# A change to a kernel

A Trainium2 kernel in raw Bass. Each change is traced through the code before it is run; then its result is given, and at the end why.

## The inputs

From the reference program:

~~~python
kernel_name = 'mk_cond_seq_d1_seqx_r4_96e6b1'
~~~

The reference program's inputs, by name, type and shape:

~~~text
x: float32 [8, 512, 256]
cond_1024: float32 [8, 256]
L0_cond_Wc: float32 [256, 1536]
L0_cond_bc: float32 [1536]
L0_cond_Wq: float32 [256, 256]
L0_cond_bq: float32 [256]
L0_cond_Wk: float32 [256, 256]
L0_cond_bk: float32 [256]
L0_cond_Wv: float32 [256, 256]
L0_cond_bv: float32 [256]
L0_cond_Wo: float32 [256, 256]
L0_cond_bo: float32 [256]
L0_cond_W1: float32 [256, 1024]
L0_cond_b1: float32 [1024]
L0_cond_W2: float32 [1024, 256]
L0_cond_b2: float32 [256]
~~~

## The kernel

This version passes the check below. Parts that the changes do not touch are left out, as marked.

~~~python
# ... lines 1 to 3 stand in the diff
F32 = mybir.dt.float32
F32R = mybir.dt.float32r
BF16 = mybir.dt.bfloat16
ALU = mybir.AluOpType
ACT = mybir.ActivationFunctionType
AXX = mybir.AxisListType.X
NB, S, H = 8, 512, 256
NH, DH = 16, 16
MLP = 4 * H
P = 128
KC = H // P
TT = S // P
JT = MLP // P
NSLOT = 6
PART_SLOTS = (((0, 1, 3), (3, 2, 2), (4, 1, 1)), ((2, 1, 3), (1, 4, 2), (0, 1, 1)))
MROW = NSLOT * DH
KROWS = MROW + 2
G = 4
NG = NH // G
STEPS = NG * TT
# ... lines 24 to 38 stand in the diff
def dit_block(nc, x, c, Wc, bc, Wq, bq, Wk, bk, Wv, bv, Wo, bo, W1, b1, W2, b2, out,
              c6_scr, parts_scr, y_scr, r_scr):
    with ExitStack() as ctx:
        def sb(name, shape, dt=F32):
            return ctx.enter_context(nc.sbuf_tensor(name, shape, dt))
        def sem(name):
            return ctx.enter_context(nc.semaphore(name))
        ps = ctx.enter_context(nc.psum_tensor("ps", [P, 8, 512], F32))
# ... lines 47 to 55 left out
        ident = sb("ident", [P, P])
# ... lines 57 to 59 left out
        xa = sb("xa", [P, TT, H])
# ... lines 61 to 69 left out
        qst = [sb(f"qst{n}", [P, NH, S], BF16) for n in (0, 1)]
        kst = [sb(f"kst{n}", [P, NH, S], BF16) for n in (0, 1)]
        stage = qst[1][:].rearrange("p h s -> p (h s)").bitcast(F32).rearrange("p (n f) -> p n f", n=2)
# ... lines 73 to 76 left out
        mx = sb("mx", [P, TT, NH])
        mrow = sb("mrow", [NH, 2, S], BF16)
# ... lines 79 to 92 left out
        x1 = sb("x1", [P, TT, H])
# ... lines 94 to 97 left out
        c_loaded, bc_loaded, bias_loaded = sem("c_loaded"), sem("bc_loaded"), sem("bias_loaded")
        wc_loaded = [sem("wc_loaded_first"), sem("wc_loaded_rest")]
        wqkvo_loaded, wmlp_loaded = [sem(f"wqkvo_loaded_{n}") for n in ("qk", "vo")], sem("wmlp_loaded")
        w_split, mlp_split = sem("w_split"), sem("mlp_split")
        c6_written, warm_set = sem("c6_written"), sem("warm_set")
        const_set, ident_set, krows_set = sem("const_set"), sem("ident_set"), sem("krows_set")
# ... lines 104 to 110 stand in the diff
        stat_done = [sem(f"stat_done{n}") for n in (1, 2)]
        rstd_done = [sem(f"rstd_done{n}") for n in (1, 2)]
# ... lines 113 to 122 left out
        parts_written = [sem(f"parts_written_{w}{m}") for w in "qk" for m in range(KC)]
# ... lines 124 to 126 left out
        s_done = sem("s_done")
        max_done = sem("max_done")
# ... lines 129 to 135 stand in the diff
        y_evac = sem("y_evac")
        y_written = [sem(f"y_written{n}") for n in (0, 1)]
# ... lines 138 to 168 left out
        def runs(i, lag):
            return not isinstance(i, int) or 0 <= i + lag < NB
        def later(i, lag, n):
            return not isinstance(i, int) or i + lag >= n
        def final(b):
            return isinstance(b, int) and b == NB - 1
        def z_of(n, b):
            return rb if n == 1 and final(b) else z[n]
        def zh_of(n, b):
            return zh[0] if final(b) else zh[n]
# ... lines 179 to 192 stand in the diff
        @block.sync
        def _(sp):
            sp.dma_start(stage[0:NB, 1, 0:H], c).then_inc(c_loaded, 16)
            sp.dma_start(xa[:], x[0].rearrange("(t p) f -> p t f", p=P)).then_inc(xa_loaded, 16)
            for k in range(KC):
                sp.dma_start(wc_half[k][:, 0:2 * H], Wc[k * P:(k + 1) * P, 0:2 * H]).then_inc(wc_loaded[0], 16)
            sp.dma_start(stage[0:NB, 1, 256:256 + 6 * H], bc.rearrange("(o f) -> o f", o=1).broadcast_to([NB, 6 * H]))\
                .then_inc(bc_loaded, 16)
            def qkvo_weights(n, w, loaded):
                sp.dma_start(stage[:, 0, n * 512:(n + 1) * 512].rearrange("p (c f) -> p c f", c=KC),
# ... lines 203 to 212 stand in the diff
            qkvo_weights(3, Wo, wqkvo_loaded[1])
            sp.dma_start(mlp_stage[:, 0:2048].rearrange("p (c f) -> p c f", c=KC), W1.rearrange("(c p) f -> p c f", p=P))\
# ... lines 215 to 219 left out
            def modulation_rows():
# ... lines 221 to 228 stand in the diff
                    if later(i, 0, 1):
# ... lines 230 to 232 left out
                if runs(i, -1):
# ... lines 234 to 249 stand in the diff
                    sp.wait_ge(xg_done, i + 1)
                    for k in range(KC):
                        sp.dma_start(yc[:, k, :], y_scr[8 * k:8 * k + 8, 0:DH, :]).then_inc(yc_loaded, 16)
                def write_parts(b, j):
                    for part, ready in enumerate((part_h, part_m, part_l)):
                        at, step, n = PART_SLOTS[j // 2][part]
                        sp.wait_ge(ready, 4 * b + j + 1)
                        sp.dma_start(parts_scr[j, at:at + (n - 1) * step + 1:step].rearrange("n p s -> p n s"),
                                     parts[:, j, part, :].unsqueeze(1).broadcast_to([P, n, S])).then_inc(parts_written[j], 16)
                def load_stack(b, w, m):
                    stk = (qst, kst)[w][par]
                    sp.wait_ge(parts_written[2 * w + m], 48 * b + 48)
                    sp.dma_start(stk[0:MROW, 8 * m:8 * m + 8, :], parts_scr[2 * w + m].rearrange("n (d h) s -> (n d) h s", d=DH))\
                        .then_inc(stack_loaded[m], 16)
                if early(i) and later(i, 2, 1):
# ... lines 265 to 269 left out
                if runs(i, 0):
                    sp.wait_ge(rec_done, i + 1)
                    sp.dma_start(r_scr.rearrange("h (a s) -> (h a) s", s=NH * S // P), rec).then_inc(r_written, 16)
                if runs(i, 2):
                    write_parts(i + 2, 2)
                    write_parts(i + 2, 3)
                if runs(i, 0):
# ... lines 277 to 279 left out
                if runs(i, 2):
                    if early(i) and later(i, 2, 1):
# ... lines 282 to 285 left out
                    if early(i) and not later(i, 2, 1):
                        modulation_rows()
                        sp.wait_ge(c6_done, 2)
# ... lines 289 to 303 stand in the diff
            schedule(step, sp)
            sp.wait_ge(out_written, 16 * NB)
        @block.gpsimd
        def _(pool):
            pool.memset(ident[:], 0.0).then_inc(ident_set, 1)
            pool.wait_ge(ident_set, 1)
            pool.affine_select(out=ident[:], in_=ident[:], compare_op=ALU.not_equal, fill=1.0, base=0,
                               pattern=[[-1, P]], channel_multiplier=1).then_inc(ident_set, 1)
            pool.memset(warm[:], 0.0).then_inc(warm_set, 1)
            pool.memset(mhalf[:], -0.5).then_inc(const_set, 1)
            pool.wait_ge(const_set, 1)
            pool.memset(vaug[1][:, :, :, DH:], 1.0).then_inc(const_set, 1)
            pool.wait_ge(const_set, 2)
            def mlp_weights():
                pool.wait_ge(mlp_split, 2)
                pool.tensor_tensor(w1[1][:].rearrange("p c f -> p (c f)"), mlp_stage[:, 0:2048],
                                   w1[0][:].rearrange("p c f -> p (c f)").bitcast(F32), ALU.subtract).then_inc(const_set, 1)
                pool.tensor_tensor(w2[1][:].rearrange("p c f -> p (c f)"), mlp_stage[:, 2048:4096],
# ... lines 322 to 327 stand in the diff
            def z_lo(n, b):
                pool.wait_ge(zh_done[n], 2 * b + 2)
                pool.tensor_tensor(zl[n][:], z[n][:], zh[n][:].bitcast(F32), ALU.subtract).then_inc(zl_done[n], 1)
            def step(i, par):
                if runs(i, -1) and not final(i - 1):
                    norm(1, i - 1)
                if runs(i, 2) and later(i, 2, 2):
                    norm(0, i + 2)
                if early(i) and not later(i, 2, 1):
# ... lines 337 to 357 left out
                if runs(i, 2):
                    b = i + 2
                    for j in range(4):
# ... lines 361 to 363 left out
                        pool.tensor_tensor(parts[:, j, 2, :], rest[:, j % 2, :], parts[:, j, 1, :], ALU.subtract).then_inc(part_l, 1)
                    if early(i) and later(i, 2, 1):
                        mlp_weights()
                    elif early(i):
                        pool.wait_ge(c6_done, 2)
                        pool.memset(vaug[0][:, :, :, DH:], 1.0).then_inc(const_set, 1)
                if runs(i, -1):
                    b = i - 1
                    for j in range(JT):
                        pool.wait_ge(hh_done, JT * b + j + 1)
                        pool.tensor_tensor(hl[:, j % HR, :], hb[:, j % HB, :], hh[:, j % HR, :].bitcast(F32), ALU.subtract).then_inc(hl_done, 1)
# ... lines 375 to 380 left out
        def _(act):
            act.wait_ge(warm_set, 1)
            act.wait_ge(c_turned, 1)
            act.activation(z[0][:, 0, 0:KC * NB], ps[:, 0, 0:KC * NB], ACT.Exp, scale=-1.0).then_inc(c_exp, 1)
            act.wait_ge(const_set, 1)
# ... lines 386 to 404 left out
            def evacuate_y(b, g):
                act.wait_ge(pv_done, STEPS * b + TT * g + TT)
# ... lines 407 to 410 left out
                act.activation(ysb[:, g % 2, :], ps[:, 4 + g % 2, :], ACT.Copy).then_inc(y_evac, 1)
            def step(i, par):
                if runs(i, 0):
                    for j in range(4):
                        act.wait_ge(parts_written[j], 48 * (i + 2) if runs(i, 1) else 48 * NB)
                    for s in range(STEPS):
                        for p in range(2):
                            act.wait_ge(st_done, 32 * i + 2 * s + p + 1)
                            if s >= 2:
                                act.wait_ge(pv_done, STEPS * i + s - 1)
                            elif later(i, 0, 1):
                                act.wait_ge(pv_done, STEPS * i)
# ... lines 423 to 434 left out
                if runs(i, 2):
# ... lines 436 to 444 left out
                    for n in range(2):
                        act.wait_ge(v_done, 2 * b + n + 1)
                        act.activation(vaug[par][:, 2 * n:2 * n + 2, :, 0:DH],
                                       ps[:, 4 + n, :].rearrange("p (t h d) -> p t h d", t=2, d=DH), ACT.Copy).then_inc(vaug_done, 1)
# ... lines 449 to 452 left out
                if runs(i, -1):
# ... lines 454 to 456 left out
                    for j in range(JT):
# ... lines 458 to 462 left out
                        act.activation(hb[:, j % HB, :], ps[:, 4 + j % 2, :], ACT.Gelu, bias=b1_t[:, j:j + 1]).then_inc(gelu_done, 1)
# ... lines 464 to 469 left out
        def _(pe):
# ... lines 471 to 486 left out
            def turn_modulation(turn, first, last):
                pe.wait_ge(c6_added, turn)
# ... lines 489 to 494 left out
            pe.wait_ge(bias_loaded, 64)
            nb = 3 * KC + JT
            pe.transpose(ps[:, 1, 0:nb], stage[0:nb, 1, 1792:1920], ident[0:nb, 0:nb]).then_inc(bias_turned, 1)
            def transposes(n, b, bank):
                pe.wait_ge(xn_done[n], b + 1)
                for k in range(KC):
                    for t in range(TT):
                        m = pe.transpose(ps[:, bank + k, t * P:(t + 1) * P], xn_of(n, b)[:, t, k * P:(k + 1) * P], ident[:])
                m.then_inc(tp_done[n], 1)
            block_at = [0]
            def scores(i, par, blocks, banks=(6, 7)):
                for _ in range(blocks if runs(i, 1) else 0):
                    n = block_at[0]
                    block_at[0] = (n + 1) % (NH * TT)
                    h, t = n // TT, n % TT
                    if n >= len(banks):
# ... lines 511 to 529 stand in the diff
                if kt == 0:
                    if g >= 2:
                        pe.wait_ge(y_evac, NG * b + g - 1)
                    elif later(b, 0, 1):
                        pe.wait_ge(x1_gated, b)
                for q in range(G):
                    m = pe.matmul(ps[32 * q:32 * q + 32, 4 + g % 2, :], vaug[par][:, kt, G * g + q, :], prob[:, s % 2, q, :],
                                  start=kt == 0, stop=kt == TT - 1, skip_group_check=True)
                m.then_inc(pv_done, 1)
            def transposed_scores(b, par, s, p):
                g, kt = s // TT, s % TT
                for q in (2 * p, 2 * p + 1):
                    m = pe.matmul(ps[:, q, :], kst[par][0:KROWS, G * g + q, kt * P:(kt + 1) * P],
# ... lines 543 to 552 stand in the diff
                for p in range(2):
                    transposed_scores(b, par, 0, p)
            def step(i, par):
                has_b, has_c, has_a, has_mlp = runs(i, 1), runs(i, 0), runs(i, 2), runs(i, -1)
# ... lines 557 to 586 stand in the diff
                        pe.wait_ge(rest_done, 4 * (i + 2))
# ... lines 588 to 597 stand in the diff
                        pe.wait_ge(w_split, 2)
                    for w in range(2):
                        for m in range(2):
                            if w == 0 and has_c:
                                pe.wait_ge(y_evac, NG * (i + 1) + m - 1)
                            for k in range(KC):
                                if w == 0 and m == 0:
                                    pe.wait_ge(zh_done[0], 2 * b + k + 1)
                                for n in range(2):
                                    pe.matmul(ps[:, QK_BANKS[2 * w + m], :], wqkvo[n][:, w, k, m * P:(m + 1) * P], zh[0][:, k, :],
                                              start=k == 0 and n == 0, stop=False)
                        pe.wait_ge(zl_done[0], b + 1)
                        for m in range(2):
                            for k in range(KC):
# ... lines 612 to 618 stand in the diff
                    for t in range(TT):
                        if t % 2 == 0:
                            pe.wait_ge(rest_done, 4 * b + t // 2 + 1)
                        for k in range(KC):
                            f = slice(t * P, (t + 1) * P)
                            m = three(ps[:, 4 + t // 2, (t % 2) * H:(t % 2 + 1) * H], zh[0][:, k, f], zl[0][:, k, f],
# ... lines 625 to 635 stand in the diff
                        f = slice(t * P, (t + 1) * P)
                        for k in range(KC):
                            for n in range(2):
                                pe.matmul(ps[:, bank + t // 2, (t % 2) * H:(t % 2 + 1) * H], yh[:, k, f], wqkvo[n][:, 3, k, :],
                                          start=k == 0 and n == 0 and t % 2 == 0, stop=False, skip_group_check=True)
                    if not final(i):
                        first_transposed(i + 1, 1 - par)
                    pe.wait_ge(yl_done, i + 1)
                    for t in range(TT):
                        f = slice(t * P, (t + 1) * P)
                        for k in range(KC):
                            m = pe.matmul(ps[:, bank + t // 2, (t % 2) * H:(t % 2 + 1) * H], yl[:, k, f], wqkvo[0][:, 3, k, :],
# ... lines 648 to 650 left out
                if has_mlp:
                    b = i - 1
                    def up(j):
# ... lines 654 to 665 left out
                        for k in range(KC):
                            for n in range(2):
                                pe.matmul(ps[:, 4 + j % 2, :], w1[n][:, k, f], zh_of(1, b)[:, k, :], start=k == 0 and n == 0, stop=False)
                        if j == 0:
                            pe.wait_ge(zl_done[1], i)
                        for k in range(KC):
                            m = pe.matmul(ps[:, 4 + j % 2, :], w1[0][:, k, f], zl_of(1, b)[:, k, :], start=False, stop=k == KC - 1)
                        m.then_inc(w1_done, 1)
                    def down(j):
                        pe.wait_ge(hl_done, JT * b + j + 1)
                        if j == 0:
                            pe.wait_ge(rest_done, 4 * (i + 3) if has_a else 4 * NB)
                            if final(b):
                                pe.wait_ge(o_gated, b)
                        for t in range(TT):
                            f = slice(t * P, (t + 1) * P)
                            m = three(ps[:, t, 0:H], hh[:, j % HR, f], hl[:, j % HR, f], w2[0][:, j, :], w2[1][:, j, :],
                                      j == 0, j == JT - 1)
# ... lines 684 to 695 stand in the diff
                            wo_products(6)
                        if final(i) and j == TURN_AT:
# ... lines 698 to 710 stand in the diff
                        pe.wait_ge(vaug_done, 2 * (i + 3))
# ... lines 712 to 714 left out
        def _(dve):
# ... lines 716 to 721 left out
            dve.tensor_tensor(yc[:, 1, 0:KC * NB], ps[:, 0, 0:KC * NB], z[0][:, 0, 64:64 + KC * NB], ALU.mult).then_inc(silu_done, 1)
            def statistics(n, b, src, t):
                if t == 0:
                    if later(b, 0, 1):
# ... lines 726 to 733 stand in the diff
            def variance(n, b):
# ... lines 735 to 741 left out
            def normalise(n, b, src, t):
                if t == 0:
                    dve.wait_ge(rstd_done[n], b + 1)
                    if n == 1 and later(b, 0, 1) and not final(b):
                        dve.wait_ge(out_written, 16 * b)
                    dve.wait_ge(stat_done[n], 3 * b + 3)
                m = dve.tensor_scalar(xn_of(n, b)[:, t, :], src[:, t, :], mv[n][:, t, 0:1], rstd[n][:, t:t + 1],
                                      ALU.subtract, ALU.mult)
                if t == TT - 1:
                    m.then_inc(xn_done[n], 1)
# ... lines 752 to 758 left out
            def add_c6(turn, first, banks):
                c6 = stage[0:NB, 1, 256 + first:256 + first + 512 * len(banks)]
                dve.wait_ge(c6_done, turn)
                dve.wait_ge(bc_loaded, 16)
                dve.tensor_tensor(c6, ps[0:NB, banks[0]:banks[-1] + 1, :].rearrange("p n f -> p (n f)"), c6, ALU.add).then_inc(c6_added, 1)
            def set_modulation(turn, first, last, scale):
                dve.wait_ge(mod_turned, turn)
                dve.tensor_copy(mod[:, first:last, :].rearrange("p n b -> p (n b)"), ps[:, 0, 64 + first * NB:64 + last * NB]).then_inc(mod_set, 1)
                dve.wait_ge(mod_set, 2 * turn - 1)
                dve.tensor_scalar(mod[:, 2 * scale:2 * scale + 2, :], mod[:, 2 * scale:2 * scale + 2, :], 1.0, None, ALU.add).then_inc(mod_set, 1)
            def split_weights(turn):
                w = slice(2 * turn, 2 * turn + 2)
                src = stage[:, 0, 1024 * turn:1024 * turn + 1024]
                dve.wait_ge(wqkvo_loaded[turn], 32)
                dve.tensor_copy(wqkvo[0][:, w].rearrange("p n c f -> p (n c f)"), src).then_inc(w_split, 1)
                dve.wait_ge(w_split, 2 * turn + 1)
                dve.tensor_tensor(wqkvo[1][:, w].rearrange("p n c f -> p (n c f)"), src,
                                  wqkvo[0][:, w].rearrange("p n c f -> p (n c f)").bitcast(F32), ALU.subtract).then_inc(w_split, 1)
            for t in range(TT):
                statistics(0, 0, xa, t)
            variance(0, 0)
            add_c6(1, 0, (1,))
            for t in range(TT):
                normalise(0, 0, xa, t)
            set_modulation(1, 0, 4, SC1)
            split_weights(0)
            dve.wait_ge(bias_turned, 1)
            dve.tensor_copy(bias_t[:], ps[:, 1, 0:3 * KC + JT]).then_inc(bias_set, 1)
            dve.wait_ge(bias_set, 1)
            block_at = [0]
            def row_max(i, blocks, banks=(6, 7)):
                if not runs(i, 1):
                    return
                for _ in range(blocks):
# ... lines 793 to 799 stand in the diff
            def z_hi(n, b):
                for k in range(KC):
                    dve.wait_ge(z_done[n], 2 * b + k + 1)
                    dve.tensor_copy(zh_of(n, b)[:, k, :], z_of(n, b)[:, k, :]).then_inc(zh_done[n], 1)
# ... lines 804 to 830 stand in the diff
                        elif has_c and n < old + new:
                            row_max(i, 1)
                        if n < 2:
                            if has_mlp and not final(i - 1):
                                for k in ln2.get(s, ())[n:n + 1]:
                                    norm_piece(1, i - 1, x1, k)
# ... lines 837 to 854 stand in the diff
                        z_lo(1, i - 1)
                def rest_of(b, j):
# ... lines 857 to 859 left out
                    elif early(i) and later(i, 2, 1):
                        dve.wait_ge(part_l, 4 * b + j - 1)
                    dve.scalar_tensor_tensor(out=rest[:, j % 2, :], in0=ps[:, QK_BANKS[j], :], scalar=bqk[:, j // 2, j % 2:j % 2 + 1],
                                             in1=parts[:, j, 0, :], op0=ALU.add, op1=ALU.subtract).then_inc(rest_done, 1)
# ... lines 864 to 883 stand in the diff
                        dve.wait_ge(yc_loaded, 32 * (i + 1))
                        dve.wait_ge(rb_loaded, 32 * (i + 1))
                        dve.tensor_tensor(yc[:], yc[:], rb[:], ALU.mult).then_inc(yn_done, 1)
                    if part == 1:
                        dve.wait_ge(v_done, 2 * (i + 3) if has_a else 2 * NB)
# ... lines 889 to 892 left out
                    if part == 2:
                        dve.wait_ge(yh_done, i + 1)
                        for k in range(KC):
                            m = dve.scalar_tensor_tensor(out=yl[:, k, :], in0=yc[:, k, :], scalar=bv_t[:, k:k + 1],
                                                         in1=yh[:, k, :].bitcast(F32), op0=ALU.add, op1=ALU.subtract)
                        m.then_inc(yl_done, 1)
                def residual(wo_out):
# ... lines 900 to 905 left out
                    dve.wait_ge(x1_gated, i + 1)
# ... lines 907 to 913 stand in the diff
                            dve.wait_ge(w2_done, JT * b + j - HR + 1)
# ... lines 915 to 926 stand in the diff
                            for part in range(3):
                                y_norm(part)
                        if final(i) and j == LN2_AT:
                            residual(ps[:, 6:8, :])
                            for t in range(TT):
                                statistics(1, i, xa, t)
                            variance(1, i)
                        if final(i) and j == LN2_AT + 1:
                            for t in range(TT):
                                normalise(1, i, xa, t)
# ... lines 937 to 940 left out
                    dve.tensor_tensor(osb[:], ps[:, 0:TT, 0:H], gm[:].unsqueeze(1).broadcast_to([P, TT, H]), ALU.mult).then_inc(o_gated, 1)
                    dve.wait_ge(o_gated, i)
                    dve.wait_ge(x1g_done, i)
# ... lines 944 to 955 stand in the diff
                if has_c and not final(i):
                    residual(ps[:, 4:6, :])
# ... lines 958 to 960 left out
def kernel(**inputs):
    import numpy as _np
    import concourse.bacc as _bacc
    from concourse import mybir as _mybir
    from concourse.bass_utils import run_bass_kernel_spmd as _run
# ... lines 966 to 982 left out
~~~

## The check

Each version is built for the chip and then run in the instruction-level simulator with its race detector on. The run must end, and the outputs must be finite and agree with the reference within bounds. A version can fail by a data race, a semaphore race, a deadlock, NaN or inf, wrong values, a read of memory that it has not written, or a refusal by the build. The simulator fills memory that was never written with NaN and refuses most reads of bytes that still belong to an earlier tile.

## Change 1, to the kernel above

~~~diff
--- before.py
+++ after.py
@@ -1,3 +1,4 @@
+from collections import namedtuple
 from contextlib import ExitStack
 import concourse.bass as bass
 from concourse import mybir
@@ -24,15 +25,15 @@
 EPS = 1e-5
 QK_BANKS = (4, 5, 2, 3)
 MOD_BANKS = (1, 6, 7)
-C_BLOCKS = (1, 0) + (3,) * (STEPS - 4) + (4, 4)
-TURN_BLOCKS, QK_BLOCKS, V_BLOCKS = (1, 1), (0, 1, 0, 1), (0, 1, 0, 1)
-UP_BLOCKS, DOWN_BLOCKS = (1, 1, 1), (2, 2, 2, 2, 2, 0, 0, 0)
-assert sum(map(sum, (C_BLOCKS, TURN_BLOCKS, QK_BLOCKS, V_BLOCKS, UP_BLOCKS, DOWN_BLOCKS))) == NH * TT
-HALF, EXTRA = NH * TT // 2, 8
-OLD_BLOCKS = (4,) * 6 + (0,) * (STEPS - 6)
-NEW_BLOCKS = (0,) * 6 + (4,) * (STEPS - 6)
-OLD_TURN = 5
-assert HALF + EXTRA + sum(OLD_BLOCKS) == NH * TT and OLD_TURN < STEPS // 2
+QUARTER, HALF, EXTRA, SECOND = NH * TT // 4, NH * TT // 2, 8, 44
+Blocks = namedtuple("Blocks", "old new turn qk v up down")
+STEADY = Blocks((0,) * STEPS, (1, 0) + (3,) * (STEPS - 4) + (4, 4), (1, 1), (0, 1, 0, 1), (0, 1, 0, 1), (1, 1, 1), (2, 2, 2, 2, 2, 0, 0, 0))
+FIRST = Blocks((4,) * 10 + (0,) * 6, (0,) * 10 + (4,) * 6, (1, 1), (0, 1, 0, 1), (0, 1, 0, 1), (), ())
+NEXT = Blocks((2, 2, 4, 4, 4, 4) + (0,) * 10, (0,) * 7 + (3, 3) + (4,) * 7, (1, 1), (1,) * 4, (1,) * 4, (2, 2, 2), (3, 3, 3, 3, 2, 0, 0, 0))
+assert sum(map(sum, STEADY)) == NH * TT and sum(map(sum, NEXT[1:])) == NH * TT
+assert QUARTER + EXTRA + sum(FIRST.old) == NH * TT and SECOND + sum(NEXT.old) == NH * TT
+FIRST_TURNS, NEXT_TURNS = {2: 4, 6: 8, 10: 12}, {6: 8}
+UP_AHEAD = 3
 WO_AT, LN2_AT, TURN_AT = 2, 5, 5
 HB, HR = 2, 3
 SH1, SC1, G1, SH2, SC2, G2 = range(6)
@@ -104,7 +105,7 @@
         c_turned, c_exp, silu_done = sem("c_turned"), sem("c_exp"), sem("silu_done")
         c6_done, c6_added, mod_turned, mod_set = sem("c6_done"), sem("c6_added"), sem("mod_turned"), sem("mod_set")
         bias_turned, bias_set = sem("bias_turned"), sem("bias_set")
-        xa_loaded = sem("xa_loaded")
+        xa_loaded, xb_loaded = sem("xa_loaded"), sem("xb_loaded")
         xd_loaded = sem("xd_loaded")
         ga_loaded = sem("ga_loaded")
         gm_loaded = sem("gm_loaded")
@@ -129,7 +130,6 @@
         mt_done = sem("mt_done")
         mrow_done = sem("mrow_done")
         m_loaded = sem("m_loaded")
-        half_turned, half_rows, half_loaded = sem("half_turned"), sem("half_rows"), sem("half_loaded")
         st_done = sem("st_done")
         exp_done = sem("exp_done")
         pv_done = sem("pv_done")
@@ -179,14 +179,21 @@
         def zl_of(n, b):
             return zl[0] if final(b) else zl[n]
         def xn_of(n, b):
+            if n == 0 and at(b, 1):
+                return x1
             return xd if n == 1 and final(b) else xn[n]
         def x1_of(b):
             return xa if final(b) else x1
-        def c_blocks(i, s):
-            return (OLD_BLOCKS[s], NEW_BLOCKS[s]) if isinstance(i, int) and i == 0 else (0, C_BLOCKS[s])
-        def tail_blocks(i):
-            new = NEW_BLOCKS if isinstance(i, int) and i == 0 else C_BLOCKS
-            return NH * TT - sum(map(sum, (new, TURN_BLOCKS, QK_BLOCKS, V_BLOCKS)))
+        def at(b, n):
+            return isinstance(b, int) and b == n
+        def blocks(i):
+            return FIRST if at(i, 0) else NEXT if at(i, 1) else STEADY
+        def c_turns(i):
+            return FIRST_TURNS if at(i, 0) else NEXT_TURNS if at(i, 1) else {}
+        def heads_of(b, head):
+            return head + (NH // 4 if at(b, 0) else NH // 2 if at(b, 1) else NH)
+        def turn_no(b, head):
+            return head // 4 + 1 if at(b, 0) else head // 8 + 5 if at(b, 1) else b + 5
         def early(i):
             return isinstance(i, int) and i < 0
         block = ctx.enter_context(nc.Block())
@@ -203,10 +210,11 @@
                              w.rearrange("(c p) f -> p c f", p=P)).then_inc(loaded, 16)
             qkvo_weights(0, Wq, wqkvo_loaded[0])
             qkvo_weights(1, Wk, wqkvo_loaded[0])
-            at = 0
+            sp.dma_start(x1[:], x[1].rearrange("(t p) f -> p t f", p=P)).then_inc(xb_loaded, 16)
+            row = 0
             for b, rows in ((bq, KC), (bk, KC), (bv, KC), (b1, JT)):
-                sp.dma_start(stage[at:at + rows, 1, 1792:1920], b.rearrange("(c p) -> c p", p=P)).then_inc(bias_loaded, 16)
-                at += rows
+                sp.dma_start(stage[row:row + rows, 1, 1792:1920], b.rearrange("(c p) -> c p", p=P)).then_inc(bias_loaded, 16)
+                row += rows
             for k in range(KC):
                 sp.dma_start(wc_half[k][:, 2 * H:], Wc[k * P:(k + 1) * P, 2 * H:]).then_inc(wc_loaded[1], 16)
             qkvo_weights(2, Wv, wqkvo_loaded[1])
@@ -221,8 +229,8 @@
                 sp.wait_ge(c6_added, 2)
                 sp.dma_start(c6_scr[:], stage[0:NB, 1, 256:256 + 6 * H]).then_inc(c6_written, 16)
             def step(i, par):
-                if runs(i, 2) and later(i, 2, 1) and not early(i) or early(i) and not later(i, 2, 1):
-                    b = i + 3 if early(i) else i + 2
+                if runs(i, 2) and not early(i):
+                    b = i + 2
                     sp.wait_ge(tp_done[0], b)
                     sp.dma_start(xa[:], x[bass.ds(b, 1)].rearrange("o (t p) f -> p (o t) f", p=P)).then_inc(xa_loaded, 16)
                 if runs(i, 0):
@@ -234,16 +242,21 @@
                     if later(i, -1, 1):
                         sp.wait_ge(o_gated, i - 1)
                     sp.dma_start(gm[:], c6_scr[bass.ds(i - 1, 1), G2 * H:(G2 + 1) * H].broadcast_to([P, H])).then_inc(gm_loaded, 16)
-                def load_maxima(stack, first, last, loaded):
+                def load_maxima(b, stack, head):
+                    last = heads_of(b, head)
+                    sp.wait_ge(mrow_done, 2 * turn_no(b, head))
                     for n in range(2):
-                        sp.dma_start(stack[MROW + n:MROW + n + 1, first:last, :], mrow[0:last - first, n, :]).then_inc(loaded, 16)
-                if runs(i, 0) and not later(i, 0, 1):
-                    sp.wait_ge(mrow_done, 2)
-                    load_maxima(qst[par], NH // 2, NH, m_loaded)
+                        sp.dma_start(stack[MROW + n:MROW + n + 1, head:last, :], mrow[0:last - head, n, :]).then_inc(m_loaded, 16)
                 if runs(i, 0):
+                    if at(i, 0):
+                        load_maxima(i, qst[par], 4)
                     for g in range(NG):
                         sp.wait_ge(y_evac, NG * i + g + 1)
                         sp.dma_start(y_scr[G * g:G * (g + 1)].rearrange("h r s -> (h r) s"), ysb[:, g % 2, :]).then_inc(y_written[g % 2], 16)
+                        if g == 0 and (at(i, 0) or at(i, 1)):
+                            load_maxima(i, qst[par], 8)
+                        if g == 1 and at(i, 0):
+                            load_maxima(i, qst[par], 12)
                     for n in range(2):
                         sp.wait_ge(y_written[n], 32 * i + 32)
                     sp.dma_start(den, y_scr[:, DH, :].rearrange("h (a s) -> h a s", s=NH * S // P)).then_inc(den_loaded, 16)
@@ -289,15 +302,12 @@
                     load_stack(i + 2, 0, 0)
                     load_stack(i + 2, 0, 1)
                     if early(i) and later(i, 2, 1):
+                        load_maxima(0, qst[1 - par], 0)
                         sp.wait_ge(const_set, 5)
                     load_stack(i + 2, 1, 0)
                     load_stack(i + 2, 1, 1)
-                if early(i) and runs(i, 1):
-                    sp.wait_ge(half_rows, 2)
-                    load_maxima(qst[1 - par], 0, NH // 2, half_loaded)
-                elif runs(i, 1):
-                    sp.wait_ge(mrow_done, 2 * i + 4)
-                    load_maxima(qst[1 - par], 0, NH, m_loaded)
+                if runs(i, 1) and not early(i):
+                    load_maxima(i + 1, qst[1 - par], 0)
                 if runs(i, -1):
                     sp.wait_ge(o_done, i)
                     sp.dma_start(out[bass.ds(i - 1, 1)].rearrange("o (t p) f -> p (o t) f", p=P), osb[:]).then_inc(out_written, 16)
@@ -322,6 +332,7 @@
                                    w2[0][:].rearrange("p c f -> p (c f)").bitcast(F32), ALU.subtract).then_inc(const_set, 1)
                 pool.wait_ge(const_set, 5)
                 pool.memset(kst[1][MROW:KROWS, :, :], -1.0).then_inc(const_set, 1)
+                pool.wait_ge(const_set, 6)
             def norm(n, b):
                 pool.wait_ge(stat_done[n], 3 * b + 3)
                 pool.tensor_tensor(rstd[n][:], vare[n][:], mhalf[:], ALU.pow).then_inc(rstd_done[n], 1)
@@ -511,19 +522,23 @@
                         pe.wait_ge(max_done, 64 * (i + 1) + n - len(banks) + 1)
                     if t == 0 and h % 8 == 0:
                         pe.wait_ge(stack_loaded[h // 8], 32 * (i + 2))
-                    if n == 0:
-                        if later(i, 1, 1):
-                            pe.wait_ge(mrow_done, 2 * (i + 1))
+                    if t == 0 and h in (8, 12) and at(i + 1, 0):
+                        pe.wait_ge(mrow_done, 2 * turn_no(0, h - 4))
+                    elif t == 0 and h == 8 and at(i + 1, 1):
+                        pe.wait_ge(mrow_done, 2 * turn_no(1, 0))
+                    elif n == 0 and later(i, 1, 1):
+                        pe.wait_ge(mrow_done, 2 * (turn_no(i + 1, 0) - 1))
                     pe.matmul(ps[:, banks[n % len(banks)], :], qst[1 - par][0:MROW, h, t * P:(t + 1) * P], kst[1 - par][0:MROW, h, :],
                               start=True, stop=True).then_inc(s_done, 1)
-            def turn_maxima(i, first=0, last=NH, turned=mt_done, bank=6):
-                if runs(i, 1):
-                    pe.wait_ge(max_done, 64 * (i + 1) + TT * last)
+            def turn_maxima(b, head, bank=6):
+                if runs(b, 0):
+                    last = heads_of(b, head)
+                    pe.wait_ge(max_done, 64 * b + TT * last)
                     if bank == 4:
                         pe.wait_ge(vaug_done, 4)
                     for t in range(TT):
-                        m = pe.transpose(ps[0:last - first, bank, t * P:(t + 1) * P], mx[:, t, first:last], ident[:])
-                    m.then_inc(turned, 1)
+                        m = pe.transpose(ps[0:last - head, bank, t * P:(t + 1) * P], mx[:, t, head:last], ident[:])
+                    m.then_inc(mt_done, 1)
             def pv(b, par, s):
                 g, kt = s // TT, s % TT
                 pe.wait_ge(exp_done, 32 * b + 2 * s + 2)
@@ -543,10 +558,7 @@
                                   qst[par][0:KROWS, G * g + q, :], start=True, stop=True)
                 m.then_inc(st_done, 1)
             def first_transposed(b, par):
-                if later(b, 0, 1):
-                    pe.wait_ge(m_loaded, 32 * (b + 1))
-                else:
-                    pe.wait_ge(half_loaded, 32)
+                pe.wait_ge(m_loaded, 32 * turn_no(b, 0))
                 pe.wait_ge(part_l, 4 * (b + 2) if runs(b, 1) else 4 * NB)
                 if later(b, 0, 2):
                     pe.wait_ge(o_gated, b - 1)
@@ -557,30 +569,30 @@
                 others = (lambda n: 0) if early(i) else (lambda n: n)
                 if has_c:
                     if not later(i, 0, 1):
-                        pe.wait_ge(const_set, 6)
+                        pe.wait_ge(const_set, 3)
                         pe.wait_ge(krows_set, 1)
                         first_transposed(i, par)
                     pe.wait_ge(vaug_done, 2 * (i + 2) if has_b else 2 * NB)
                     for s in range(STEPS):
-                        old, new = c_blocks(i, s)
+                        old, new, turn = blocks(i).old[s], blocks(i).new[s], c_turns(i).get(s)
                         def between(first, last):
                             scores(i - 1, 1 - par, min(last, old) - first)
                             scores(i, par, min(last, old + new) - max(first, old))
-                        if s == STEPS // 2 and not later(i, 0, 1):
-                            pe.wait_ge(m_loaded, 32)
+                        if s in (4, 8, 12) and at(i, 0) or s == 8 and at(i, 1):
+                            pe.wait_ge(m_loaded, 32 * turn_no(i, s))
                         for p in range(2):
                             if s:
                                 pe.wait_ge(exp_done, 32 * i + 2 * s - 1 + p)
                                 transposed_scores(i, par, s, p)
-                            if later(i, 0, 1):
+                            if turn is None and not at(i, 0):
                                 between(p, p + 1)
-                            elif p == 1:
+                            elif turn is None and p == 1:
                                 between(0, 2)
+                        if turn is not None:
+                            turn_maxima(i, turn)
                         if s:
                             pv(i, par, s - 1)
-                        between(2, old + new)
-                        if s == OLD_TURN and not later(i, 0, 1):
-                            turn_maxima(i - 1, NH // 2, NH)
+                        between(2 if turn is None else 0, old + new)
                     pe.wait_ge(exp_done, 32 * (i + 1))
                 if has_a:
                     if later(i, 2, 1) and not has_c:
@@ -588,10 +600,10 @@
                     transposes(0, i + 2, 2)
                 if has_c:
                     pv(i, par, STEPS - 1)
-                scores(i, par, others(TURN_BLOCKS[0]))
+                scores(i, par, others(blocks(i).turn[0]))
                 if has_mlp and not final(i - 1):
                     transposes(1, i - 1, 0)
-                scores(i, par, others(TURN_BLOCKS[1]))
+                scores(i, par, others(blocks(i).turn[1]))
                 if has_a:
                     b = i + 2
                     if not later(i, 2, 1):
@@ -612,7 +624,7 @@
                                 last = pe.matmul(ps[:, QK_BANKS[2 * w + m], :], wqkvo[0][:, w, k, m * P:(m + 1) * P], zl[0][:, k, :],
                                                  start=False, stop=k == KC - 1)
                             last.then_inc(qk_done, 1)
-                            scores(i, par, others(QK_BLOCKS[2 * w + m]))
+                            scores(i, par, others(blocks(i).qk[2 * w + m]))
                     if not later(i, 2, 1):
                         modulation((1, 2))
                         pe.wait_ge(w_split, 4)
@@ -625,11 +637,11 @@
                                       wqkvo[0][:, 2, k, :], wqkvo[1][:, 2, k, :], k == 0 and t % 2 == 0)
                         if t % 2:
                             m.then_inc(v_done, 1)
-                        scores(i, par, others(V_BLOCKS[t]))
+                        scores(i, par, others(blocks(i).v[t]))
                     if not later(i, 2, 1):
                         turn_modulation(2, 4, 12)
                 else:
-                    scores(i, par, others(sum(QK_BLOCKS + V_BLOCKS)))
+                    scores(i, par, others(sum(blocks(i).qk + blocks(i).v)))
                 def wo_products(bank):
                     pe.wait_ge(yh_done, i + 1)
                     for t in range(TT):
@@ -684,12 +696,12 @@
                         m.then_inc(w2_done, 1)
                     for j in range(3):
                         up(j)
-                        scores(i, par, UP_BLOCKS[j])
+                        scores(i, par, blocks(i).up[j])
                     for j in range(JT):
                         down(j)
-                        scores(i, par, DOWN_BLOCKS[j])
+                        scores(i, par, blocks(i).down[j])
                         if j == 5:
-                            turn_maxima(i)
+                            turn_maxima(i + 1, 0)
                         if j + 3 < JT:
                             up(j + 3)
                         if final(i) and j == WO_AT:
@@ -698,13 +710,16 @@
                             pe.wait_ge(x1_gated, NB)
                             transposes(1, i, 6)
                 elif early(i):
-                    scores(i, par, HALF + 2, (6, 7, 0, 1))
-                    turn_maxima(i, 0, NH // 2, half_turned, 4)
+                    scores(i, par, QUARTER + 2, (6, 7, 0, 1))
+                    turn_maxima(i + 1, 0, 4)
                     scores(i, par, EXTRA - 2)
                 else:
-                    scores(i, par, tail_blocks(i))
-                    turn_maxima(i)
+                    scores(i, par, HALF - block_at[0])
+                    turn_maxima(i + 1, 0)
+                    scores(i, par, SECOND - HALF)
                 if has_c and not final(i):
+                    if at(i, 0):
+                        pe.wait_ge(const_set, 6)
                     if has_mlp:
                         pe.wait_ge(gelu_done, JT * i)
                     elif has_a:
@@ -726,8 +741,10 @@
                         dve.wait_ge(xn_done[n], b)
                     if n == 1:
                         dve.wait_ge(x1_done, b + 1)
+                    elif at(b, 1):
+                        dve.wait_ge(xb_loaded, 16)
                     else:
-                        dve.wait_ge(xa_loaded, 16 * (b + 1))
+                        dve.wait_ge(xa_loaded, 16 if at(b, 0) else 16 * b)
                 m = dve.bn_stats(stats[n][:, t, :], src[:, t, :])
                 if t == TT - 1:
                     m.then_inc(stat_done[n], 1)
@@ -793,7 +810,7 @@
                     n = block_at[0]
                     block_at[0] = (n + 1) % (NH * TT)
                     if n == 0 and later(i, 1, 1):
-                        dve.wait_ge(mt_done, i + 1)
+                        dve.wait_ge(mt_done, turn_no(i + 1, 0) - 1)
                     dve.wait_ge(s_done, 64 * (i + 1) + n + 1)
                     h, t = n // TT, n % TT
                     dve.tensor_reduce(mx[:, t, h:h + 1], ps[:, banks[n % len(banks)], :], AXX, ALU.max).then_inc(max_done, 1)
@@ -804,27 +821,25 @@
             def z_lo(n, b):
                 dve.wait_ge(zh_done[n], 2 * (b + 1))
                 dve.tensor_tensor(zl_of(n, b)[:], z_of(n, b)[:], zh_of(n, b)[:].bitcast(F32), ALU.subtract).then_inc(zl_done[n], 1)
-            def maxima_rows(i, heads=NH, turned=mt_done, done=mrow_done, bank=6):
-                if not runs(i, 1):
+            def maxima_rows(b, head, bank=6):
+                if not runs(b, 0):
                     return
-                if turned is mt_done:
-                    dve.wait_ge(mt_done, i + 2)
-                    if later(i, 1, 1):
-                        dve.wait_ge(m_loaded, 32 * (i + 1))
-                    else:
-                        dve.wait_ge(half_loaded, 32)
-                else:
-                    dve.wait_ge(turned, 1)
-                dve.tensor_copy(mrow[0:heads, 0, :], ps[0:heads, bank, :]).then_inc(done, 1)
-                dve.wait_ge(done, 2 * (i + 1) + 1)
-                dve.tensor_tensor(mrow[0:heads, 1, :], ps[0:heads, bank, :], mrow[0:heads, 0, :], ALU.subtract).then_inc(done, 1)
+                heads, turn = heads_of(b, head) - head, turn_no(b, head)
+                dve.wait_ge(mt_done, turn)
+                if not at(b, 0) or head:
+                    dve.wait_ge(m_loaded, 32 * (turn - 1))
+                dve.tensor_copy(mrow[0:heads, 0, :], ps[0:heads, bank, :]).then_inc(mrow_done, 1)
+                dve.wait_ge(mrow_done, 2 * (turn - 1) + 1)
+                dve.tensor_tensor(mrow[0:heads, 1, :], ps[0:heads, bank, :], mrow[0:heads, 0, :], ALU.subtract).then_inc(mrow_done, 1)
             def step(i, par):
                 has_b, has_c, has_a, has_mlp = runs(i, 1), runs(i, 0), runs(i, 2), runs(i, -1)
                 others = (lambda n: 0) if early(i) else (lambda n: n)
                 ln2 = {2: (0, 1), 3: (2, 3), 4: (4,), 7: (5, 6), 8: (7, 8)}
                 ln1 = {5: (0, 1), 6: (2, 3), 9: (4,), 12: (5, 6), 13: (7, 8)}
                 for s in range(STEPS):
-                    old, new = c_blocks(i, s)
+                    old, new = blocks(i).old[s], blocks(i).new[s]
+                    if has_c and s in c_turns(i):
+                        maxima_rows(i, c_turns(i)[s])
                     for n in range(max(4, old)):
                         if has_c and n < old:
                             row_max(i - 1, 1)
@@ -837,18 +852,15 @@
                             if has_a and later(i, 2, 2):
                                 for k in ln1.get(s, ())[n:n + 1]:
                                     norm_piece(0, i + 2, xa, k)
-                    if s == OLD_TURN and has_c and not later(i, 0, 1):
-                        maxima_rows(i - 1, NH // 2)
-                row_max(i, others(TURN_BLOCKS[0]))
+                row_max(i, others(blocks(i).turn[0]))
                 if has_a:
                     z_hi(0, i + 2)
                     z_lo(0, i + 2)
                 if has_a and not later(i, 2, 1):
                     for t in range(TT):
-                        statistics(0, 1, xa, t)
+                        statistics(0, 1, x1, t)
                     variance(0, 1)
-                    split_weights(1)
-                row_max(i, others(TURN_BLOCKS[1]))
+                row_max(i, others(blocks(i).turn[1]))
                 if has_mlp and not final(i - 1):
                     z_hi(1, i - 1)
                     if not has_a:
@@ -864,20 +876,22 @@
                     dve.wait_ge(rest_done, 4 * b + j + 1)
                     dve.tensor_copy(parts[:, j, 1, :], rest[:, j % 2, :]).then_inc(part_m, 1)
                 for j in range(4):
+                    if j == 2 and has_a and not later(i, 2, 1):
+                        split_weights(1)
+                        for t in range(TT):
+                            normalise(0, 1, x1, t)
                     if j == 3:
-                        row_max(i, others(QK_BLOCKS[3] + sum(V_BLOCKS[0:2])))
+                        row_max(i, others(blocks(i).qk[3] + sum(blocks(i).v[0:2])))
                     if has_a:
                         rest_of(i + 2, j)
                     if j == 3 and has_c:
                         dve.wait_ge(den_loaded, 16 * (i + 1))
                         dve.reciprocal(rec, den).then_inc(rec_done, 1)
                     if j < 3:
-                        row_max(i, others(QK_BLOCKS[j]))
-                row_max(i, others(sum(V_BLOCKS[2:4])))
+                        row_max(i, others(blocks(i).qk[j]))
+                row_max(i, others(sum(blocks(i).v[2:4])))
                 if has_a and not later(i, 2, 1):
                     add_c6(2, 512, (6, 7))
-                    for t in range(TT):
-                        normalise(0, 1, xa, t)
                     set_modulation(2, 4, 12, SC2)
                 def y_norm(part):
                     if part == 0:
@@ -907,7 +921,7 @@
                     dve.tensor_tensor(x1_of(i)[:], x1_of(i)[:], xd[:], ALU.add).then_inc(x1_done, 1)
                 if has_mlp:
                     b = i - 1
-                    row_max(i, UP_BLOCKS[0])
+                    row_max(i, blocks(i).up[0])
                     for j in range(JT):
                         dve.wait_ge(gelu_done, JT * b + j + 1)
                         if j >= HR:
@@ -915,12 +929,12 @@
                         elif later(i, -1, 1):
                             dve.wait_ge(w2_done, JT * b)
                         dve.tensor_copy(hh[:, j % HR, :], hb[:, j % HB, :]).then_inc(hh_done, 1)
-                        if j + 1 < len(UP_BLOCKS):
-                            row_max(i, UP_BLOCKS[j + 1])
+                        if j + 1 < UP_AHEAD:
+                            row_max(i, blocks(i).up[j + 1])
                         elif j >= 2:
-                            row_max(i, DOWN_BLOCKS[j - 2])
+                            row_max(i, blocks(i).down[j - 2])
                         if j == JT - 1:
-                            maxima_rows(i)
+                            maxima_rows(i + 1, 0)
                         if j >= 5 and has_c and not final(i):
                             y_norm(j - 5)
                         if final(i) and j == WO_AT:
@@ -944,12 +958,13 @@
                     dve.tensor_tensor(osb[:], osb[:], x1_of(b)[:], ALU.add).then_inc(o_done, 1)
                 else:
                     if early(i):
-                        row_max(i, HALF + 2, (6, 7, 0, 1))
-                        maxima_rows(i, NH // 2, half_turned, half_rows, 4)
+                        row_max(i, QUARTER + 2, (6, 7, 0, 1))
+                        maxima_rows(i + 1, 0, 4)
                         row_max(i, EXTRA - 2)
                     else:
-                        row_max(i, tail_blocks(i))
-                        maxima_rows(i)
+                        row_max(i, HALF - block_at[0])
+                        maxima_rows(i + 1, 0)
+                        row_max(i, SECOND - HALF)
                     if has_c:
                         for part in range(3):
                             y_norm(part)
~~~

### Trace

1. Hunks in order.
- Constants: the block schedules become FIRST, NEXT and STEADY, with turn tables and SECOND = 44.
- Semaphores: `xb_loaded` is added; `half_turned`, `half_rows` and `half_loaded` go.
- Helpers: `at`, `blocks`, `c_turns`, `heads_of`, `turn_no`; `xn_of(0, 1)` becomes `x1`.
- sync: x[1] goes to `x1`; `load_maxima` runs per head range on `m_loaded`, three more times in step 0 and once more in step 1.
- gpsimd: a wait on `const_set` 6.
- tensor: the `scores` waits, `turn_maxima` (bank 6, or 4 at the start), `m_loaded` waits, the `const_set` 6 wait moved, new block counts.
- vector: statistics and normalise of block 1 on `x1`, `split_weights(1)` moved, `maxima_rows` generalised.

2. Block counts. STEADY is 45+2+2+2+3+10 = 64. FIRST.old is 40, and 16+8+40 = 64. FIRST.new is 24, and turn, qk and v add 6, giving 30. The tail of step 0 then does 32-30 = 2, a turn, and 12 more, reaching 44. NEXT.old is 20, and 44+20 = 64. NEXT's remaining fields are 34+2+4+4+6+14 = 64. The asserts hold. PE and DVE take the same total in each interval.

3. Are the rows turned before their maxima exist? At s=2, head 4 needs `max_done` 32; 24+8 = 32 are issued. At s=6, 24+24 = 48. At s=10, 64. In step 1 at s=6, 44+20 = 64. All are met by earlier instructions.

4. Does bank 6 get overwritten after a turn? Turn 2 is followed by n=32 (h=8), which waits `mrow_done` 4; turn 3 by n=48 (h=12), which waits 6. Turn 4 is followed by n=0 of block 1, which waits 2*(5-1) = 8. Turn 5 is followed by n=32 of block 1, which waits 10. Turn 6 is followed by n=0 of block 2, which waits 12. Closed. The early switch from four banks to two at n=18 waits for `max_done` 17, which covers block 16, the last user of bank 6.

5. Is `mrow` reloaded too soon? `maxima_rows` waits `m_loaded` 32*(turn-1), and each `load_maxima` adds 32. PE waits 64, 96 and 128 before s=4, 8 and 12, matching turns 2, 3 and 4; block 1 waits 160 and then 192. Sync interleaves these with `y_evac` 1 and 2, which arrive after s=3 and s=7 are multiplied. The evacuation of group 2 needs only earlier writes. No cycle appears.

6. `x1` as the landing place of x[1]: statistics wait `xb_loaded` 16. normalise writes `x1` in place, each t reading its own slice. The PE transposes then read it after `xn_done`. The vector engine's later write in `residual` comes after its `z_done` waits for block 1, and z depends on those transposes. `xa` gets x[2] after `tp_done[0]` 2, and its wait is 16*2 = 32, the second load. Closed on the printed lines.

7. `const_set`: PE now needs only 3 (both `vaug` memsets) before block 0 and waits 6 before `first_transposed(1)`, where the -1 rows of `kst[1]` are first read. Closed. `split_weights(1)` moves after rest 1 of block 0; PE waits `w_split` 4 only after its qk products. No cycle.

8. Moving scores later also moves the waits inside them: `pe.wait_ge(stack_loaded[h // 8], 32 * (i + 2))` at t == 0 and h % 8 == 0. For block 1 (i=0), h=8 is n=32. In the old code NEW_BLOCKS gives four per step from s=6, so n=32 falls at s=14, before `transposes(0, 2)` and the qk products of block 2. In the new code the C loop gives 24, and turn, qk and v raise this to 30. The tail takes n=30 and 31. So n=32, with the wait for `stack_loaded[1]` >= 64, comes after qk and V of block 2.

9. Who depended on the earlier wait? `load_stack(1, w, 1)` reads `parts_scr[1]` and `parts_scr[3]`. `write_parts(2, 1)` and `write_parts(2, 3)` write those same DRAM bytes, since `parts_scr[j, ...]` has no index for the block. The waits printed in `write_parts` are `ready` >= 4*b+j+1 on part_h, part_m and part_l. Those come from block 2's `qk_done`, hence from PE before n=32. In the old code that chain ran through PE's wait on `stack_loaded[1]` 64. In the new one it does not.

10. Does another wait order the read before the write? The n=0 wait is on `stack_loaded[0]`, which the m=0 loads raise. `m_loaded` counts other DMAs. `parts_written` says that the block-1 writes landed, not that the stack reads finished. Being issued on the same sync queue does not serve by itself: the Trainium skill's page "DMA: Bandwidth & Descriptors" says that completion is not FIFO per issuing engine, that nothing orders DMAs across the 16 engines, and that the completion semaphore is the ordering to use. The left-out lines after `if early(i) and later(i, 2, 1):` run for i=-1 if they belong to that branch, so they could protect block 1's writes but not block 2's. A wait elsewhere in left-out lines cannot be excluded.

11. Other blocks. In step 1, block 2's new C blocks are 34, so n=32 falls at s=15, before block 3's qk. Steady steps give 45. Only step 0 loses the order. `load_stack(2, 0, 1)` can add to `stack_loaded[1]` before PE's wait for 64 on block 1's loads. This comes after `write_parts(2, 1)`, because the load waits for `parts_written[1]`.

12. Weighing. The counts, turns, banks and `m_loaded` values agree. The likely exposed point is the DRAM overwrite of `parts_scr[1]` by block 2 while block 1's m=1 stack read has no printed wait on its own `stack_loaded[1]` count before it. The forecast is a data race on `parts_scr`, with the reservation that a left-out wait could still close it.

Verdict before the run: it fails with a data race (chance of passing: 36 in 100).

### Result

The version passed the check. It also gave the right result on a Trainium2 chip.

## Why change 1 passed

A near version failed with a data race:

~~~text
RaceCondition: Serialization hazard (Pool instruction with Q7 core 0 writing SBUF partitions 96-111 then Pool instruction with Q7 core 6 writing SBUF partitions 96-111): the earlier instruction is Pool instruction #24 and engine Pool is only synchronized with Pool instructions through #23 when the current instruction issues; two Q7 cores both reading, or both writing, the same 16 SBUF partitions at the same time can corrupt data and hang the Pool engine (seen on trn2 hardware). Make the Pool engine wait for the earlier instruction's completion before it issues the current one.
Earlier instruction:
[cut]
~~~

From that version to this one:

~~~diff
--- before.py
+++ after.py
@@ -333,4 +333,5 @@
                 pool.wait_ge(const_set, 5)
                 pool.memset(kst[1][MROW:KROWS, :, :], -1.0).then_inc(const_set, 1)
+                pool.wait_ge(const_set, 6)
             def norm(n, b):
                 pool.wait_ge(stat_done[n], 3 * b + 3)
~~~

The easiest thing to break was the order of two Pool instructions. `pool.memset(kst[1][MROW:KROWS, :, :], -1.0)` starts at partition 96 and covers 96 and 97. Q7 cores are counted from the operand's start partition, so core 0 writes there. The next full-height Pool write, likely `rstd[0]` in `norm(0, 2)`, starts at partition 0, and its core 6 serves 96-111. The message gives the deciding rule: Pool must wait for the earlier instruction to complete. It names the cores and partitions but, as printed, not the pair.

In the passing kernel the order came indirectly. PE waited `const_set` 6 before `first_transposed(0)`. The step-0 scores followed, DVE's `row_max` waited for them through `s_done`, and DVE's statistics of block 2 came after. `norm(0, 2)` waits for those through `stat_done[0]` 9. The change lowers PE's early wait to 3 and puts 6 at the end of step 0, so that chain is cut.

The added `pool.wait_ge(const_set, 6)` restores the order on Pool itself. The increments are mhalf, `vaug[1]`, `vaug[0]`, two MLP subtractions and this memset, so 6 means that the memset completed. The near version lacks only that line.

The trace in hindsight. The forecast was wrong. Step 7 went wrong by omission: it closed `const_set` after checking only what PE itself reads, the `vaug` memsets and the -1 rows. It never asked what else the old PE wait of 6 ordered, or why a hunk adds a wait right after a memset at partition 96. Comparing that operand with the next Pool operand, and following the old chain through `s_done` and `stat_done[0]`, would have shown the real risk.

Steps 8 to 12 found that the wait of `stack_loaded[1]` for 64 moves behind block 2's qk products; the counts 24, 30 and n=32 are right. The skill page on DMA supports refusing queue order as protection. But step 12 turned a wait that it had not found into a forecast, although step 10 had said that left-out lines could hold one. The detector reported no race on `parts_scr` in this version. The trace did not find which wait orders it.

To carry over. When a cross-engine wait is lowered or moved, trace everything it ordered indirectly, including two Pool instructions whose operands start at different partitions and so put different Q7 cores on the same 16 partitions.
